# A change to a kernel

A Trainium2 kernel in raw Bass for eight cores. Each change is traced through the code before it is run; then its result is given, and at the end why.

## The inputs

From the reference program:

~~~python
kernel_name = 'mk_seq_postln_d1_jaxref_1024_da2124'
def setup_inputs(seed: int = 0):
    np.random.seed(seed)
    _w = jnp.asarray
    def _L0_attn_setup():
        import jax, jax.numpy as jnp
        import numpy as np
        B, T = (4, 2048)
        D_MODEL = 1024
        N_HEADS = 8
        HEAD_DIM = 256
        KV_LRANK = 64
        def _orthogonalize_per_head(w):
            chunks = w.reshape(N_HEADS, HEAD_DIM, D_MODEL)
            def ns(m):
                A = m @ m.T
                Bm = 1.5 * jnp.eye(HEAD_DIM, dtype=m.dtype) - 0.5 * A
                return Bm @ m
            return jax.vmap(ns)(chunks).reshape(w.shape)
        key = jax.random.key(seed)
        ks = jax.random.split(key, 6)
        def lin(k, out_dim, in_dim):
            bound = 1.0 / np.sqrt(in_dim)
            return jax.random.uniform(k, (out_dim, in_dim), jnp.float32, -bound, bound)
        Wq = _orthogonalize_per_head(lin(ks[0], N_HEADS * HEAD_DIM, D_MODEL))
        return {'x': jax.random.normal(ks[1], (B, T, D_MODEL), jnp.float32), 'Wq': Wq, 'Wkv_down': lin(ks[2], KV_LRANK, D_MODEL), 'Wk_up': lin(ks[3], N_HEADS * HEAD_DIM, KV_LRANK), 'Wv_up': lin(ks[4], N_HEADS * HEAD_DIM, KV_LRANK), 'Wo': lin(ks[5], D_MODEL, N_HEADS * HEAD_DIM)}
    _L0_attn_in = _L0_attn_setup()
    def _L0_ffn_setup():
        import jax, jax.numpy as jnp
        import numpy as np
        NUM_EXPERTS = 8
        EXPERT_CAPACITY = 2.0
        DIM = 1024
        HIDDEN_DIM = 4096
        key = jax.random.key(seed)
        k_x, k_g, k_w1, k_w2 = jax.random.split(key, 4)
        n, t, d, f, e = (8, 1024, DIM, HIDDEN_DIM, NUM_EXPERTS)
        x = jax.random.normal(k_x, (n, t, d), dtype=jnp.float32)
        gate_w = jax.random.normal(k_g, (e, d), dtype=jnp.float32) * 0.02
        w1 = jax.random.normal(k_w1, (e, d, f), dtype=jnp.float32) * 0.02
        w2 = jax.random.normal(k_w2, (e, f, d), dtype=jnp.float32) * 0.02
        return {'x': x, 'gate_w': gate_w, 'w1': w1, 'w2': w2}
    _L0_ffn_in = _L0_ffn_setup()
    _d = {
        "L0_attn_x": _L0_attn_in["x"],
        "L0_attn_Wq": _L0_attn_in["Wq"],
        "L0_attn_Wkv_down": _L0_attn_in["Wkv_down"],
        "L0_attn_Wk_up": _L0_attn_in["Wk_up"],
        "L0_attn_Wv_up": _L0_attn_in["Wv_up"],
        "L0_attn_Wo": _L0_attn_in["Wo"],
        "L0_ffn_gate_w": _L0_ffn_in["gate_w"],
        "L0_ffn_w1": _L0_ffn_in["w1"],
        "L0_ffn_w2": _L0_ffn_in["w2"],
    }
    _x0 = _d["L0_attn_x"]
    _d["L0_attn_x"] = jax.random.normal(jax.random.fold_in(jax.random.key(seed), 1), (16, 2048, 1024), dtype=_x0.dtype)
    del _x0
    return _d
~~~

## The kernel

This version passes the check below. Parts that the changes do not touch are left out, as marked.

~~~python
from contextlib import ExitStack
import numpy as np
import concourse.bass as bass
import concourse.mybir as mybir
from concourse.bass_utils import run_bass_kernel_spmd
from concourse.bass import IndirectOffsetOnAxis
F32 = mybir.dt.float32
BF16 = mybir.dt.bfloat16
U32 = mybir.dt.uint32
AF = mybir.ActivationFunctionType
ALU = mybir.AluOpType
AX = mybir.AxisListType
NB = 2
T = 2048
# ... lines 15 to 21 left out
NBE = NB * NE
RPB = 32
NR = NB * RPB
NIT = NE * NB
NRAD = 15
EPS = 1e-5
BASE = 16512
KB = 1024
NZ = NB * 16
DIG0 = 43
def head(r):
    return r % H
def block(r):
# ... lines 35 to 48 stand in the diff
    for m in range(1, NR // 2):
        if s == q_step(m):
            return ("q", m)
    for i in range(NZ_LOOP):
        if s == z_step(i):
            return ("z", i)
    if s == 8:
# ... lines 56 to 63 stand in the diff
        return ("wt", 2)
    if s == 9:
        return ("g", 0)
    if 18 <= s <= 21:
        return ("lt", s - 18)
# ... lines 69 to 85 left out
def number_slots():
    no, act, dve = {}, [], []
    for s in range(-LEAD, NR):
        for j in range(8):
            for key, job in ((("x", s, 1), first_job(s) if j == first_at(s) else None),
                             (("x", s, 2), second_job(s) if j == 5 else None),
                             (("max", s, j), ("max", j) if s + LEAD < NR else None)):
                if job is not None:
# ... lines 94 to 97 left out
SLOT, ACT_AT, DVE_AT = number_slots()
def build():
    nc = bass.Bass("TRN2", target_bir_lowering=False)
    st = ExitStack()
    x_d = nc.dram_tensor("x", [NB, T, D], F32, kind="ExternalInput").ap()
    xT_d = nc.dram_tensor("xT", [NB, D, T], F32, kind="ExternalInput").ap()
# ... lines 104 to 112 left out
    dig_d = nc.dram_tensor("dig", [128, NRAD, 3], U32, kind="ExternalInput").ap()
    out_d = nc.dram_tensor("out", [NB, T, D], F32, kind="ExternalOutput").ap()
    xg_d = [nc.dram_tensor(f"xg{b}", [T, D], BF16, kind="Internal").ap() for b in range(NB)]
    ffna_d = [nc.dram_tensor(f"ffna{b}", [T, D], F32, kind="Internal").ap() for b in range(NB)]
    def sem(name):
        return st.enter_context(nc.semaphore(name))
    s_pj, s_p1, s_tt, s_s, s_pv = sem("s_pj"), sem("s_p1"), sem("s_tt"), sem("s_s"), sem("s_pv")
    s_z, s_ct, s_px, s_ij, s_xt, s_h, s_y = (sem("s_z"), sem("s_ct"), sem("s_px"), sem("s_ij"), sem("s_xt"),
                                             sem("s_h"), sem("s_y"))
    s_own, s_init, s_pjv, s_lz, s_p1v = sem("s_own"), sem("s_init"), sem("s_pjv"), sem("s_lz"), sem("s_p1v")
    s_neg, s_tc, s_nrm, s_zs, s_zd = sem("s_neg"), sem("s_tc"), sem("s_nrm"), sem("s_zs"), sem("s_zd")
# ... lines 124 to 130 left out
    s_qz, s_x1, s_own_g, s_val, s_l2d = sem("s_qz"), sem("s_x1"), sem("s_own_g"), sem("s_val"), sem("s_l2d")
# ... lines 132 to 136 left out
    s_mr = [sem(f"s_mr{i}") for i in range(2)]
# ... lines 138 to 151 left out
    def at(name, shape, dtype, off):
        return nc.alloc_sbuf_tensor_at(name, shape, dtype, offset=off).ap()
    R1 = BASE
    R2 = R1 + 16 * KB
    R3 = R2 + 32 * KB
    R4 = R3 + 32 * KB
    R5 = R4 + 16 * KB
    R7 = R5 + 32 * KB
    R8 = R7 + 32 * KB
    R9 = R8 + 16 * KB
    RK = R9 + 16 * KB
    W1_AT = (R2, R2 + 16 * KB, R4, R1)
    w1_sb = [at(f"w1p{p}", [128, 8, 1024], BF16, W1_AT[p]) for p in range(4)]
    w2_sb = [at(f"w2h{dc}", [128, 32, 512], BF16, (R3, R7)[dc]) for dc in range(2)]
    hT_sb = at("hT", [128, 32, 512], BF16, R5)
    y_sb = at("y", [128, 4, D], F32, R8)
    xinT_sb = at("xinT", [128, 8, 512], BF16, R9)
    xn_sb = at("xn", [128, 4, D], BF16, R9 + 8 * KB)
    rows_sb = at("rows", [128, 4, D], F32, R9)
    l2_sb = [at(f"l2_{n}", [128, D], F32, W1_AT[n // 4] + n % 4 * 4 * KB) for n in range(16)]
    xT_sb = [at(f"xTs{b}", [128, 8, T], BF16, (R2, R3)[b]) for b in range(NB)]
# ... lines 173 to 179 stand in the diff
    E_sb = at("E", [128, 8, 512], BF16, R5 + 22 * KB)
    rS_sb = [at(f"rS{i}", [128, 512], F32, (R5 + 30 * KB, R8)[i]) for i in range(2)]
    oT_sb = at("oT", [128, 4, T], BF16, R7)
    zt_sb = at("zt", [128, 2, D], F32, R7 + 16 * KB)
    zx_sb = at("zx", [128, 2, D], F32, R5 + 22 * KB)
    woT_sb = at("woTs", [128, 8, 512], BF16, R7 + 16 * KB)
    xt_sb = at("xt", [128, 2, D], F32, R7 + 24 * KB)
    junk_sb = at("junk", [128, D], BF16, R8 + 2 * KB)
    wg_sb = at("wg", [128, 4, 1032], BF16, R8 + 4 * KB)
    A_sb = at("A", [128, 8, 512], BF16, R9)
    wv_sb = at("wvs", [128, 16, 128], BF16, R9 + 8 * KB)
    wkg_sb = at("wkg", [128, 8, 72], BF16, R9 + 12 * KB)
    off = [RK]
    def keep(name, shape, dtype, size):
        o = off[0]
        off[0] += (size + 31) // 32 * 32
        return at(name, shape, dtype, o)
    id_sb = keep("ids", [128, 128], BF16, 256)
    up_sb = keep("ups", [128, 128], BF16, 256)
    io_sb = keep("ios", [128, 128], BF16, 256)
    one_sb = keep("ones", [128, 128], BF16, 256)
    pt_sb = keep("pts", [128, 16, 2], F32, 128)
    dig_sb = keep("digs", [128, NRAD, 3], U32, 180)
    smk_sb = keep("smk", [128, NE, 16], F32, 512)
    lg_sb = keep("lg", [128, 32, NE], F32, 1024)
    P_sb = keep("P", [128, NBE, 16], F32, 1024)
    val_sb = keep("val", [128, NBE, 16, 5], BF16, 2560)
    lo_sb = keep("lo", [128, NBE, 16], BF16, 512)
    hi_sb = keep("hi", [128, NBE, 16], BF16, 512)
    ix_sb = keep("ix", [128, NBE, 4], U32, 256)
    g_sb = keep("g", [128, NBE, 4], F32, 256)
    B_sb = keep("B", [128, 16, 128], BF16, 4096)
    m4_sb = keep("m4", [128, 16, 4], BF16, 128)
    R_sb = keep("R", [128, 16, 4, 5], BF16, 640)
    ixf_sb = keep("ixf", [128, 4, 5], F32, 80)
    s1_sb = keep("s1", [128, 32, 2], F32, 256)
    ssq_sb = keep("ssq", [128, 32], F32, 128)
    mean_sb = keep("mean", [128, 32], F32, 128)
    rstd_sb = keep("rstd", [128, 32], F32, 128)
    nmr_sb = keep("nmr", [128, 32], F32, 128)
# ... lines 220 to 228 stand in the diff
    mh_sb = keep("mh", [128, 1], F32, 4)
    ixo_sb = keep("ixo", [128, 4], U32, 16)
    cand_sb, cmp_sb, bsel_sb, part_sb, gt_sb, eq_sb, inc_sb, exc_sb = [], [], [], [], [], [], [], []
    need_sb, pos_sb, tmp_sb, tm2_sb, pex_sb, gsel_sb, res_sb = [], [], [], [], [], [], []
    for b in range(NB):
        base = (R1, R9 + 8 * KB)[b]
# ... lines 235 to 249 left out
    ps_t = st.enter_context(nc.psum_tensor("ps", [128, 4096], F32))
    ps = [ps_t[:, q * 512:(q + 1) * 512] for q in range(8)]
    pw = [ps_t[:, 1024:2048], ps_t[:, 2048:3072]]
    psb = [ps[q].bitcast(BF16) for q in range(8)]
# ... lines 254 to 265 left out
    def column(it):
        return it % NB * NE + it // NB
    flat = "p a b -> p (a b)"
    with nc.Block() as blk:
        @blk.tensor
        def tensor_prog(t):
            def key_weights(bank, p):
                t.wait_ge(s_wq[p], 16)
                for c in range(8):
                    for h in range(2):
                        for k in range(2):
                            mm = t.matmul(bank[:, c * 128 + h * 64:c * 128 + (h + 1) * 64],
                                          wq_sb[:, p * 4 + h * 2 + k, c * 128:(c + 1) * 128],
                                          wk_sb[:, p * 4 + h * 2 + k, :], start=(k == 0), stop=(k == 1))
                return mm
            def queries(bank, m):
                p, qc, b = m % 4, m // 4 % 4, m // 16
                for k in range(8):
                    mm = t.matmul(bank, A_sb[:, k, p * 128:(p + 1) * 128], xT_sb[b][:, k, qc * 512:(qc + 1) * 512],
                                  start=(k == 0), stop=(k == 7))
                return mm
            def latents(u, k):
                t.wait_ge(s_xT0[u][k], 16)
                for i in range(2):
                    c0 = u * 1024 + i * 512
                    mm = t.matmul(ps[2 - 2 * u + i][0:72, :], wkg_sb[:, k, :], xT_sb[0][:, k, c0:c0 + 512],
                                  start=(k == 0), stop=(k == 7))
                if k == 7:
                    mm.then_inc(s_pj, 1)
                for tq in range(8):
                    tp = u * 8 + tq
                    mm = t.matmul(ps[4 + tp // 4][:, tp % 4 * 72:(tp % 4 + 1) * 72],
                                  xT_sb[0][:, k, tp * 128:(tp + 1) * 128], wkg_sb[:, k, :],
                                  start=(k == 0 and tp % 4 == 0), stop=(k == 7 and tp % 4 == 3))
                    if k == 7 and tp % 4 == 3:
                        mm.then_inc(s_pj, 1)
            t.wait_ge(s_sm, 2 * 16)
            key_weights(pw[0], 0).then_inc(s_pj, 1)
            t.wait_ge(s_init, 13)
# ... lines 305 to 307 left out
            t.wait_ge(s_pjv, 1)
            queries(ps[4], 0).then_inc(s_pj, 1)
            t.wait_ge(s_pja, 4)
            t.wait_ge(s_pjv, 3)
            t.wait_ge(s_lz, 1)
            t.wait_ge(s_qz, 1)
            def free_slot(n):
                if n >= 2:
                    t.wait_ge(s_p1v, DVE_AT[n - 2])
                    t.wait_ge(s_p1a, ACT_AT[n - 2])
            def emptied(n):
                t.wait_ge(s_p1v, DVE_AT[n])
                t.wait_ge(s_p1a, ACT_AT[n])
            def gate_product(bank, i):
                tp = i % 16
                for p in range(4):
                    mm = t.matmul(bank, oT_sb[:, p, tp * 128:(tp + 1) * 128], wg_sb[:, p, 1024:1032], start=(p == 0),
                                  stop=(p == 3))
                return mm
            def output_tile(bank, i):
                tp = i % 16
                for p in range(4):
                    lhs = oT_sb[:, p, tp * 128:(tp + 1) * 128]
                    t.matmul(bank[:, 0:512], lhs, wg_sb[:, p, 0:512], start=(p == 0), stop=(p == 3))
                    mm = t.matmul(bank[:, 512:1024], lhs, wg_sb[:, p, 512:1024], start=(p == 0), stop=(p == 3))
                return mm
            def side_job(s, which, job):
                n = SLOT[("x", s, which)]
                kind, i = job
                bank = pw[n % 2]
# ... lines 338 to 344 stand in the diff
                elif kind == "a":
                    mm = key_weights(bank, i)
                elif kind == "wo":
                    t.wait_ge(s_wo[i], 16)
                    t.wait_ge(s_wv, 16)
                    for dc in range(2):
                        for k in range(4):
                            mm = t.matmul(bank[:, dc * 512:(dc + 1) * 512], wv_sb[:, 4 * i + k, :],
                                          wo_sb[:, 4 * i + k, dc * 512:(dc + 1) * 512], start=(k == 0), stop=(k == 3))
                elif kind == "wt":
                    emptied(SLOT[("x", 7, 2)])
                    for p in (i, i + 1):
                        for c in range(8):
                            mm = t.transpose(psb[2 + n % 2 * 2 + p % 2][:, c * 128:(c + 1) * 128],
                                             wg_sb[:, p, c * 128:(c + 1) * 128], id_sb[:, :])
                elif kind == "g":
                    emptied(SLOT[("x", 8, 2)])
# ... lines 362 to 365 left out
                    for c in range(8):
                        mm = t.matmul(bank[:, 32:40], one_sb[:, :], wkg_sb[:, c, 64:72], start=(c == 0), stop=(c == 7))
                elif kind == "lt":
                    t.wait_ge(s_xT1, 8 * 16)
                    for k in range(8):
                        mm = t.matmul(bank[0:72, 0:512], wkg_sb[:, k, :], xT_sb[1][:, k, i * 512:(i + 1) * 512],
                                      start=(k == 0), stop=(k == 7))
                elif kind == "nt":
                    for tq in range(4):
                        tp = i * 4 + tq
                        for k in range(8):
                            mm = t.matmul(bank[:, tq * 72:(tq + 1) * 72], xT_sb[1][:, k, tp * 128:(tp + 1) * 128],
                                          wkg_sb[:, k, :], start=(k == 0), stop=(k == 7))
                else:
                    t.wait_ge(s_nrm, 8 * (i // 4 + 1))
                    if i == 0:
                        emptied(SLOT[("x", 9, 2)])
                    mm = output_tile(bank, i)
                mm.then_inc(s_p1, 1)
            def selection(b, i, bank):
                if i < NRAD:
                    t.wait_ge(s_par, b * NRAD + i + 1)
                    t.matmul(bank[:, 320:344], one_sb[:, :], part_sb[b][:, i % 2, :], start=True,
                             stop=True).then_inc(s_ct, 1)
                elif i == NRAD:
# ... lines 391 to 399 left out
                    t.matmul(bank[:, 384:512], one_sb[:, :], exc_sb[b][:, :], start=False,
                             stop=True).then_inc(s_ct, 1)
            def pv(n):
                g, kp = n // 16, n % 16
                h, b = head(g), batch(g)
# ... lines 405 to 411 stand in the diff
                        t.wait_ge(s_ix, 1)
                t.wait_ge(s_exp, n + 1)
                t.matmul(ps[6 + g % 2], lv_sb[b][:, kp, 64:192] if h % 2 == 0 else lv_sb[b][:, kp, 0:128],
                         E_sb[:, n % 8, :], start=(kp == 0), stop=(kp == 15)).then_inc(s_pv, 1)
            def slot_list(it, bank):
                t.wait_ge(s_bm, it + 1)
                t.wait_ge(s_ix, it)
                for tp in range(16):
                    mm = t.matmul(bank[:, 64:84], B_sb[:, tp, :], R_sb[:, tp, :, :].rearrange("p a v -> p (a v)"),
                                  start=(tp == 0), stop=(tp == 15))
                mm.then_inc(s_ij, 1)
            for s in range(-LEAD, NR):
                r2 = s + LEAD
                if r2 < NR and r2 >= 4:
                    emptied(SLOT[("x", q_step(r2 // 2), 1)])
                if r2 == RPB:
                    emptied(SLOT[("x", 25, 2)])
                    t.wait_ge(s_lz, 3)
                if s == 1 - LEAD:
                    t.wait_ge(s_pja, 6)
                    t.wait_ge(s_lz, 2)
                for kp in range(16):
                    if kp == 2 * first_at(s) and first_job(s) is not None:
# ... lines 435 to 453 stand in the diff
                        side = ps[6 + (s + 1) % 2]
                        if s >= 1:
                            t.wait_ge(s_nrm, s)
                        if DIG0 <= s < DIG0 + NRAD + 2:
                            selection(0, s - DIG0, side)
                        if first_job(s) is not None and first_job(s)[0] == "z":
                            gate_product(side[:, 256:264], first_job(s)[1]).then_inc(s_z, 1)
# ... lines 461 to 479 stand in the diff
            pv(NR * 16 - 2)
            pv(NR * 16 - 1)
            def turn_rows(it, a):
                n = it * 4 + a
                t.wait_ge(s_gx[a], (it + 1) * 16)
                if n >= 2:
                    t.wait_ge(s_xe, n - 1)
                for c in range(8):
                    mm = t.transpose(psb[5 + n % 2][:, c * 128:(c + 1) * 128], xn_sb[:, a, c * 128:(c + 1) * 128],
                                     id_sb[:, :])
                mm.then_inc(s_xt, 1)
# ... lines 491 to 497 left out
            def between(p):
                if p < 8:
                    selection(1, 7 + p, ps[7])
                elif p == 8:
                    selection(1, NRAD, ps[7])
                elif p == 10:
                    t.wait_ge(s_cv, 2 * NRAD + 3)
                    selection(1, NRAD + 1, ps[7])
                elif p == 12:
                    t.wait_ge(s_cv, 2 * NRAD + 4)
                    slot_list(1, ps[7])
# ... lines 509 to 513 left out
            t.wait_ge(s_exp, NR * 16)
            t.wait_ge(s_p1v, DVE_AT[-1])
            t.wait_ge(s_p1a, ACT_AT[-1])
            t.wait_ge(s_nrm, NR - 1)
            for a in range(4):
                turn_rows(0, a)
            for it in range(NIT):
                e = it // NB
                t.wait_ge(s_xe, (it + 1) * 4)
                for j in range(32):
# ... lines 524 to 528 left out
                    for k in range(8):
                        mm = t.matmul(ps[n % 3], w1_sb[j // 8][:, k, (j % 8) * 128:(j % 8 + 1) * 128],
                                      xinT_sb[:, k, :], start=(k == 0), stop=(k == 7))
                    mm.then_inc(s_h, 1)
                    if it == 0 and j in (1, 4, 7, 10):
                        if j == 1:
                            t.wait_ge(s_nrm, NR)
# ... lines 536 to 538 left out
                    if it == 1 and j == 4:
                        slot_list(2, ps[7])
                    if it > 0 and j == 16 and it + 2 < NIT:
                        slot_list(it + 2, ps[7])
                t.wait_ge(s_zs, NZ - NZ_LOOP)
                for i in range(8):
# ... lines 545 to 552 left out
                    for fc in range(32):
# ... lines 554 to 557 left out
                        mm = t.matmul(ps[3 + n % 2], hT_sb[:, fc, sp * 128:(sp + 1) * 128], w2_sb[dc][:, fc, :],
                                      start=(fc == 0), stop=(fc == 31))
                    mm.then_inc(s_y, 1)
# ... lines 561 to 565 left out
        def vector_prog(v):
            n_own = [0]
            def own(inst):
                n_own[0] += 1
                inst.then_inc(s_own, 1)
                v.wait_ge(s_own, n_own[0])
            v.memset(one_sb[:, :], 1.0).then_inc(s_init, 1)
# ... lines 573 to 582 stand in the diff
            v.memset(smk_sb[:, :, 0:1], 0.0).then_inc(s_init, 1)
            def natural(bank, b, i):
                nat = bank[:, 0:288].rearrange("p (a m) -> p a m", a=4)
                v.tensor_copy(lv_sb[b][:, i * 4:(i + 1) * 4, 64:128], nat[:, :, 0:64])
                return v.tensor_copy(lg_sb[:, b * 16 + i * 4:b * 16 + (i + 1) * 4, :], nat[:, :, 64:72])
            for i in range(2):
# ... lines 589 to 597 stand in the diff
                v.tensor_tensor(out=oT_sb[half(h), h // 2, qc * 512:(qc + 1) * 512], in0=ps[6 + g % 2][half(h), :],
                                in1=rS_sb[g % 2][half(h), :], op=ALU.mult).then_inc(s_nrm, 1)
            def residual(i, banks):
                u = i % 2
                v.wait_ge(s_xl[u], (i // 2 + 1) * 16)
# ... lines 603 to 613 left out
            def moments(i):
                own(v.tensor_scalar(out=mean_sb[:, i:i + 1], in0=s1_sb[:, i, 0:1], scalar1=s1_sb[:, i, 1:2],
                                    scalar2=-1.0 / D, op0=ALU.add, op1=ALU.mult))
                v.wait_ge(s_sq, i + 1)
                v.scalar_tensor_tensor(out=var_sb[:, i:i + 1], in0=mean_sb[:, i:i + 1], scalar=mean_sb[:, i:i + 1],
                                       in1=ssq_sb[:, i:i + 1], op0=ALU.mult, op1=ALU.subtract).then_inc(s_var, 1)
            def gate_shift(b):
                lg = lg_sb[:, b * 16:(b + 1) * 16, :]
                full = [128, 16, NE]
                own(v.tensor_tensor(out=pex_sb[b][:, :, :],
                                    in0=mean_sb[:, b * 16:(b + 1) * 16].unsqueeze(2).to_broadcast(full),
                                    in1=sg_sb[:, :].unsqueeze(1).to_broadcast(full), op=ALU.mult))
                own(v.tensor_tensor(out=lg, in0=lg, in1=pex_sb[b][:, :, :], op=ALU.add))
            def gate_norm(b):
                lg = lg_sb[:, b * 16:(b + 1) * 16, :]
                full = [128, 16, NE]
                v.wait_ge(s_rd, (b + 1) * 16)
                own(v.tensor_tensor(out=lg, in0=lg, in1=rstd_sb[:, b * 16:(b + 1) * 16].unsqueeze(2).to_broadcast(full),
                                    op=ALU.mult))
                own(v.reduce_max(sm_sb[:, 0, :], lg, axis=AX.X))
                v.tensor_tensor(out=lg, in0=lg, in1=sm_sb[:, 0, :].unsqueeze(2).to_broadcast(full),
                                op=ALU.subtract).then_inc(s_lg, 1)
            def gate_scale(b):
                v.wait_ge(s_gex, b + 1)
                own(v.reduce_sum(sm_sb[:, 0, :], pex_sb[b][:, :, :], axis=AX.X))
# ... lines 639 to 644 left out
            def digit_try(b, i):
                wide = [128, NE, 3, 16]
                own(v.tensor_tensor(out=cand_sb[b][:, :, :],
                                    in0=bsel_sb[b][:, i % 2, :, 0:1].bitcast(U32).to_broadcast([128, NE, 3]),
                                    in1=dig_sb[:, i, :].unsqueeze(1).to_broadcast([128, NE, 3]), op=ALU.bitwise_or))
                own(v.tensor_tensor(out=cmp_sb[b][:, :, :, :],
                                    in0=P_sb[:, b * NE:(b + 1) * NE, :].unsqueeze(2).to_broadcast(wide),
                                    in1=cand_sb[b][:, :, :].bitcast(F32).unsqueeze(3).to_broadcast(wide),
                                    op=ALU.is_ge))
                with nc.allow_low_precision(reason="counts up to 16 are exact"):
                    v.reduce_sum(part_sb[b][:, i % 2, :], cmp_sb[b][:, :, :, :], axis=AX.X).then_inc(s_par, 1)
            def digit_take(b, i, bank):
                v.wait_ge(s_ct, b * (NRAD + 2) + i + 1)
# ... lines 658 to 661 left out
                v.wait_ge(s_cv, b * (NRAD + 2) + i + 1)
                own(v.reduce_max(bsel_sb[b][:, (i + 1) % 2, :, 0:1], bsel_sb[b][:, i % 2, :, :], axis=AX.X))
# ... lines 664 to 668 left out
            def ties(b):
                P = P_sb[:, b * NE:(b + 1) * NE, :]
                thr = bsel_sb[b][:, NRAD % 2, :, 0:1].to_broadcast([128, NE, 16])
                own(v.tensor_tensor(out=gt_sb[b][:, :, :], in0=P, in1=thr, op=ALU.is_gt))
                with nc.allow_low_precision(reason="counts up to 16 are exact"):
                    v.reduce_sum(part_sb[b][:, 1, 0:NE], gt_sb[b][:, :, :], axis=AX.X).then_inc(s_eq, 1)
                own(v.tensor_tensor(out=eq_sb[b][:, :, :], in0=P, in1=thr, op=ALU.is_equal))
                earlier(b, eq_sb[b][:, :, :], s_eq)
            def chosen(b, bank):
                gsel = gsel_sb[b][:, :, :]
                v.wait_ge(s_ct, b * (NRAD + 2) + NRAD + 1)
# ... lines 680 to 684 left out
                v.wait_ge(s_cv, b * (NRAD + 2) + NRAD + 1)
# ... lines 686 to 688 left out
            def positions(b, bank):
                v.wait_ge(s_ct, (b + 1) * (NRAD + 2))
                v.tensor_copy(pos_sb[b][:, :], bank[:, 384:512]).then_inc(s_cv, 1)
            def places(b):
                pos, tmp, tm2 = pos_sb[b][:, :], tmp_sb[b][:, :], tm2_sb[b][:, :]
                v.wait_ge(s_cv, (b + 1) * (NRAD + 2))
# ... lines 695 to 703 left out
            def slot_masks(it):
                c = column(it)
                v.wait_ge(s_val, it % NB + 1)
# ... lines 707 to 722 left out
                                       op0=ALU.mult, op1=ALU.add).then_inc(s_ix, 1)
            def side_job(s, which, job):
                n = SLOT[("x", s, which)]
                kind, i = job
                bank = pw[n % 2]
# ... lines 728 to 734 stand in the diff
                    v.tensor_copy(woT_sb[:, :, (i + 1) * 128:(i + 2) * 128],
                                  psb[3 + n % 2 * 2].rearrange("p (c q) -> p c q", c=8)).then_inc(s_p1v, 1)
                elif kind == "g":
                    v.tensor_copy(sg_sb[:, :], bank[:, 32:40])
                    v.tensor_copy(wg_sb[:, :, 1024:1032],
                                  bank[:, 0:32].rearrange("p (a e) -> p a e", a=4)).then_inc(s_p1v, 1)
                elif kind == "nt":
                    natural(bank, 1, i).then_inc(s_p1v, 1)
                elif kind == "z":
# ... lines 744 to 765 stand in the diff
                        side_job(s, 2, second_job(s))
# ... lines 767 to 787 stand in the diff
                            digit_take(0, s - DIG0, ps[side])
                        if s == DIG0 + NRAD:
# ... lines 790 to 800 stand in the diff
                if s == DIG0 + NRAD + 1:
                    places(0)
                if s == DIG0 + NRAD + 2:
                    slot_masks(0)
                if s == DIG0 + NRAD + 3:
                    slot_values(0, ps[6 + (s + 1) % 2])
            def take_rows(it, a):
                n = it * 4 + a
                v.wait_ge(s_xt, n + 1)
                v.tensor_copy(xinT_sb[:, :, a * 128:(a + 1) * 128],
                              psb[5 + n % 2].rearrange("p (c q) -> p c q", c=8)).then_inc(s_xe, 1)
            for a in range(4):
                take_rows(0, a)
            normalise(NR - 1)
            for i in range(NZ_LOOP, NZ):
# ... lines 816 to 820 left out
                moments(i)
            gate_shift(1)
            gate_norm(1)
            gate_scale(1)
            digit_try(1, 0)
            for i in range(7):
                digit_take(1, i, ps[7])
                digit_try(1, i + 1)
            def between(p):
                if p < 8:
                    digit_take(1, 7 + p, ps[7])
                    if p < 7:
                        digit_try(1, 8 + p)
                    else:
                        ties(1)
# ... lines 836 to 867 left out
            for it in range(NIT):
# ... lines 869 to 879 left out
                if it == NIT - 1:
                    v.tensor_scalar(out=ixo_sb[:, :], in0=ix_sb[:, c, :], scalar1=float(T), scalar2=None,
# ... lines 882 to 888 left out
                for i in range(8):
# ... lines 890 to 903 left out
                    if it == NIT - 1:
                        row = rows_sb[:, sp, dc * 512:(dc + 1) * 512]
                        v.scalar_tensor_tensor(out=row, in0=ps[3 + i % 2], scalar=g_sb[:, c, sp:sp + 1], in1=row,
# ... lines 907 to 918 left out
        def scalar_prog(c):
            n_own = [0]
            def own(inst):
                n_own[0] += 1
                inst.then_inc(s_own_a, 1)
                c.wait_ge(s_own_a, n_own[0])
            c.preload_act_table_set("natural_log_exp_and_others")
            c.wait_ge(s_pj, 1)
            c.copy(A_sb[:, :, 0:128], pw[0].rearrange("p (c q) -> p c q", c=8)).then_inc(s_pja, 1)
            c.wait_ge(s_init, 13)
            c.wait_ge(s_pj, 2)
            for i in range(2):
                c.copy(latS[0][0:64, i * 512:(i + 1) * 512], ps[2 + i][0:64, :]).then_inc(s_pja, 1)
            c.wait_ge(s_pj, 5)
            c.copy(q_sb[0:64, 0, :], ps[4][0:64, :]).then_inc(s_pja, 1)
            c.wait_ge(s_pj, 6)
            for i in range(2):
                c.copy(latS[0][0:64, (2 + i) * 512:(3 + i) * 512], ps[i][0:64, :]).then_inc(s_pja, 1)
# ... lines 937 to 942 left out
            def inv_sum(g):
                h = head(g)
                c.wait_ge(s_ln, g + 1)
                c.activation(out=rS_sb[g % 2][half(h), :], in_=rS_sb[g % 2][half(h), :], func=AF.Exp,
                             scale=-1.0).then_inc(s_rs, 1)
            def side_job(s, which, job):
                n = SLOT[("x", s, which)]
                kind, i = job
                bank = pw[n % 2]
                if kind in BY_ACT:
                    c.wait_ge(s_p1, n + 1)
                if kind == "q":
                    c.copy(q_sb[0:64, 2 * i % 8, :], bank[0:64, 0:512]).then_inc(s_p1a, 1)
# ... lines 956 to 960 left out
                elif kind == "wt":
                    c.copy(woT_sb[:, :, i * 128:(i + 1) * 128],
                           psb[2 + n % 2 * 2].rearrange("p (c q) -> p c q", c=8)).then_inc(s_p1a, 1)
                elif kind == "lt":
                    c.copy(latS[1][0:64, i * 512:(i + 1) * 512], bank[0:64, 0:512]).then_inc(s_p1a, 1)
# ... lines 966 to 980 left out
                    s_gex, 1)
            for s in range(-LEAD, NR):
                now = first_job(s)
                before = first_job(s - 1)
                for kp in range(16):
# ... lines 986 to 1004 stand in the diff
                    if s >= 0:
                        c.wait_ge(s_s, n + 1)
                        if n >= 8:
                            c.wait_ge(s_pv, n - 7)
                        c.activation(out=E_sb[:, n % 8, :], in_=ps[n % 2], func=AF.Exp,
                                     scale=1.0 / 16.0).then_inc(s_exp, 1)
            log_sum(NR - 1)
            inv_sum(NR - 1)
# ... lines 1013 to 1050 left out
        def gpsimd_prog(g):
            n_own = [0]
            def own(inst):
                n_own[0] += 1
                inst.then_inc(s_own_g, 1)
                g.wait_ge(s_own_g, n_own[0])
            def load_wq(p):
                g.dma_start(out=wq_sb[:, 4 * p:4 * p + 4, :],
                            in_=wq_d[p * 512:(p + 1) * 512, :].rearrange("(c p) f -> p c f", p=128)).then_inc(
                                s_wq[p], 16)
            g.dma_start(out=wkg_sb[:, :, :], in_=wkg_d[:, :, :]).then_inc(s_sm, 16)
            g.dma_start(out=wk_sb[:, :, :], in_=wk_d[:, :, :]).then_inc(s_sm, 16)
            load_wq(0)
# ... lines 1064 to 1070 stand in the diff
            load_wq(1)
            g.dma_start(out=id_sb[:, :], in_=cst_d[:, 0:128]).then_inc(s_cst, 16)
            g.dma_start(out=up_sb[:, :], in_=cst_d[:, 128:256]).then_inc(s_cst, 16)
            g.dma_start(out=io_sb[:, :], in_=cst_d[:, 256:384]).then_inc(s_cst, 16)
# ... lines 1075 to 1081 stand in the diff
                                s_wo[p], 16)
            g.wait_ge(s_p1, SLOT[("x", 7, 2)] + 1)
            for c in range(8):
                g.dma_start(out=xT_sb[1][:, c, :], in_=xT_d[1, c * 128:(c + 1) * 128, :]).then_inc(s_xT1, 16)
            def load_w1(e, p):
# ... lines 1087 to 1093 left out
            def gather(it):
                b, e = it % NB, it // NB
# ... lines 1096 to 1130 left out
            for i in range(NZ):
                if i == NZ_LOOP - 1:
# ... lines 1133 to 1135 left out
                    g.wait_ge(s_cv, NRAD + 2)
# ... lines 1137 to 1143 left out
                if 8 <= i < 16:
                    g.wait_ge(s_p1, SLOT[("x", q_step(15), 1)] + 1)
# ... lines 1146 to 1153 left out
                if 24 <= i < 28:
                    g.wait_ge(s_p1, SLOT[("x", q_step(31), 1)] + 1)
# ... lines 1156 to 1163 left out
            for it in range(NIT):
                b, e = it % NB, it // NB
                if it + 1 < NIT:
                    gather(it + 1)
                if b == NB - 1 and e + 1 < NE:
# ... lines 1169 to 1186 left out
                if b == NB - 1 and e + 1 < NE:
# ... lines 1188 to 1208 left out
        def sync_prog(y):
            y.dma_start(out=pt_sb[:, :, :], in_=pt_d[:, :, :]).then_inc(s_tab, 16)
            y.dma_start(out=dig_sb[:, :, :], in_=dig_d[:, :, :]).then_inc(s_tab, 16)
            def load_x(i):
                if i >= 2:
                    if i - 2 < NZ_LOOP:
                        y.wait_ge(s_p1v, DVE_AT[SLOT[("x", z_step(i - 2), 1)]])
# ... lines 1216 to 1219 left out
            def store_x1(i):
                y.wait_ge(s_x1, i + 1)
                y.dma_start(out=ffna_d[i // 16][i % 16 * 128:(i % 16 + 1) * 128, :], in_=ztile(i)).then_inc(
                    s_x1f[i % 2], 16)
            for s in range(-2, NR):
# ... lines 1225 to 1235 stand in the diff
                for i in range(NZ_LOOP):
                    if s == z_step(i) + 1:
                        store_x1(i)
            load_x(NZ_LOOP + 2)
            load_x(NZ_LOOP + 3)
# ... lines 1241 to 1286 left out
def kernel(L0_attn_x, L0_attn_Wq, L0_attn_Wkv_down, L0_attn_Wk_up, L0_attn_Wv_up,
# ... lines 1288 to 1291 left out
    wkg = np.concatenate([np.asarray(L0_attn_Wkv_down).T, np.asarray(L0_ffn_gate_w).T], axis=1)
# ... lines 1293 to 1298 left out
    woT = np.ascontiguousarray(np.asarray(L0_attn_Wo).T)
# ... lines 1300 to 1302 left out
    cst = np.concatenate([np.eye(128), k[:, None] < k[None, :], np.broadcast_to(k[None, :], (128, 128))],
                         axis=1).astype(np.float32)
    pt = np.stack([np.broadcast_to(k[:, None], (128, 16)), np.broadcast_to(np.arange(16)[None, :], (128, 16))],
                  axis=2).astype(np.float32)
    digits = [[d << (2 * (NRAD - 1 - i)) for d in (1, 2, 3)] for i in range(NRAD)]
    dig = np.ascontiguousarray(np.broadcast_to(np.array(digits, np.uint32)[None], (128, NRAD, 3)))
# ... lines 1309 to 1317 left out
    out = np.concatenate([r["out"] for r in res.results], axis=0)
    return out.reshape(16, T, D).astype(np.float32)
~~~

## The check

Each version is built for the chip and then run in the instruction-level simulator with its race detector on. The run must end, and the outputs must be finite and agree with the reference within bounds. A version can fail by a data race, a semaphore race, a deadlock, NaN or inf, wrong values, a read of memory that it has not written, or a refusal by the build. The simulator fills memory that was never written with NaN and refuses most reads of bytes that still belong to an earlier tile.

## Change 1, to the kernel above

~~~diff
--- before.py
+++ after.py
@@ -35,14 +35,14 @@
     return r % RPB // H
 def batch(r):
     return r // RPB
-LEAD = 3
+LEAD = 4
 NZ_LOOP = 28
 def max_item(s, j):
-    return (j // 4, j % 4, s + LEAD) if s < 2 - LEAD else (s + LEAD, j // 2, j % 2)
+    return (j // 2, (s + LEAD) * 2 + j % 2) if s < 2 - LEAD else ((s + LEAD) % 2 * 2 + j // 4, j % 4)
 def first_at(s):
-    return 0 if s == -1 else 2
+    return 0 if s == -2 else 3
 def q_step(m):
-    return m - 2 if m < 3 else 2 * m - 5
+    return m - 3 if m < 3 else 2 * m - 5
 def z_step(i):
     return 10 + 2 * i if i < 25 else 35 + i
 def first_job(s):
@@ -56,8 +56,8 @@
         return ("wt", 0)
     return None
 def second_job(s):
-    if -2 <= s <= 0:
-        return ("a", s + 3)
+    if -3 <= s <= -1:
+        return ("a", s + 4)
     if 4 <= s <= 7:
         return ("wo", s - 4)
     if s == 8:
@@ -173,7 +173,7 @@
     wq_sb = at("wqs", [128, 16, D], BF16, R3)
     wo_sb = at("wos", [128, 16, D], BF16, R3)
     latS = [at(f"latS{b}", [128, T], BF16, (R4, R5 + 8 * KB)[b]) for b in range(NB)]
-    latZ = [at(f"latZ{b}", [128, T], BF16, (R4, R5 + 8 * KB)[b] + 4 * KB) for b in range(NB)]
+    latR = [at(f"latR{b}", [128, T], BF16, (R4, R5 + 8 * KB)[b] + 4 * KB) for b in range(NB)]
     lv_sb = [at(f"lv{b}", [128, 16, 192], BF16, (R4, R5 + 8 * KB)[b] + 8 * KB) for b in range(NB)]
     wk_sb = at("wks", [128, 16, LR], BF16, R4 + 14 * KB)
     q_sb = at("qs", [128, 8, 512], BF16, R5)
@@ -220,9 +220,9 @@
     var_sb = keep("var", [128, 32], F32, 128)
     sg_sb = keep("sg", [128, NE], F32, 32)
     sm_sb = keep("sm", [128, 2, 16], F32, 128)
-    mx_sb = keep("mx", [128, 2, 4, 2], F32, 64)
-    neg_sb = keep("neg", [128, 2, 128], BF16, 512)
-    tT_sb = keep("tT", [128, 2, 128], BF16, 512)
+    mx_sb = keep("mx", [128, 2, 2, 4, 4], F32, 256)
+    neg_sb = keep("neg", [128, 128], BF16, 256)
+    tT_sb = keep("tT", [128, 128], BF16, 256)
     bn_sb = keep("bn", [128, 4, 2, 6], F32, 192)
     mv_sb = keep("mv", [128, 4, 8], F32, 128)
     eps_sb = keep("eps", [128, 1], F32, 4)
@@ -338,7 +338,7 @@
                 free_slot(n)
                 if kind == "q":
                     if i < 4:
-                        emptied(SLOT[("x", i - 3, 2)])
+                        emptied(SLOT[("x", i - 4, 2)])
                     if i == 16:
                         t.wait_ge(s_xT1, 8 * 16)
                     mm = queries(bank[:, 0:512], i)
@@ -405,7 +405,7 @@
                 if kp == 0:
                     if g >= 2:
                         t.wait_ge(s_nrm, g - 1)
-                    t.wait_ge(s_tc, min(g + 2, NR))
+                    t.wait_ge(s_tc, min((g + 1) // 2 + 1, NR // 2))
                     t.wait_ge(s_zd, tiles_upto(g - 1))
                     t.wait_ge(s_cv, min(max(g - DIG0, 0), NRAD + 2))
                     if g == DIG0 + NRAD + 4:
@@ -435,19 +435,19 @@
                         side_job(s, 1, first_job(s))
                     if kp == 10 and second_job(s) is not None:
                         side_job(s, 2, second_job(s))
-                    if s == -1 and kp == 0:
-                        emptied(SLOT[("x", -1, 1)])
+                    if s == -2 and kp == 0:
+                        emptied(SLOT[("x", s, 1)])
                     if r2 < NR:
-                        r, j, kh = max_item(s, kp // 2)
-                        hb = kp % 2
-                        k0 = kh * 1024 + hb * 512
+                        ra = r2 // 2 * 2
+                        j, kc = max_item(s, kp // 2)
                         n = SLOT[("max", s, kp // 2)]
-                        if hb == 0:
+                        if kp % 2 == 0:
                             free_slot(n)
-                        mm = t.matmul(pw[n % 2][:, hb * 512:(hb + 1) * 512], q_sb[:, r % 8, j * 128:(j + 1) * 128],
-                                      latZ[batch(r)][:, k0:k0 + 512], start=True, stop=True)
-                        if hb == 1:
-                            mm.then_inc(s_p1, 1)
+                            t.matmul(pw[n % 2][:, 0:512], q_sb[0:64, ra % 8, j * 128:(j + 1) * 128],
+                                     latS[batch(r2)][0:64, kc * 512:(kc + 1) * 512], start=True, stop=True)
+                            t.matmul(pw[n % 2][:, 512:1024], q_sb[64:128, (ra + 1) % 8, j * 128:(j + 1) * 128],
+                                     latR[batch(r2)][64:128, kc * 512:(kc + 1) * 512], start=True,
+                                     stop=True).then_inc(s_p1, 1)
                             if s == -LEAD:
                                 latents(1, kp // 2)
                     if kp == 9:
@@ -461,19 +461,19 @@
                         if s == -2:
                             t.wait_ge(s_pjv, 5)
                             t.wait_ge(s_cst, 3 * 16)
+                        if s % 2 == 0 and -2 <= s < NR - 2:
+                            t.wait_ge(s_neg, (s + 2) // 2 + 1)
+                            t.transpose(psb[6 + (s + 1) % 2][:, 0:128], neg_sb[:, :], id_sb[:, :]).then_inc(s_tt, 1)
                         if s == DIG0 + NRAD + 3:
                             slot_list(0, side)
-                        if s >= -2 and s + 2 < NR:
-                            t.wait_ge(s_neg, s + 3)
-                            t.transpose(psb[6 + (s + 1) % 2][:, 0:128], neg_sb[:, s % 2, :],
-                                        id_sb[:, :]).then_inc(s_tt, 1)
                     if s >= 0:
                         n = s * 16 + kp
                         if kp == 0:
                             t.wait_ge(s_mr[s % 2], (s // 2 + 1) * 64)
                         if n >= 2:
                             t.wait_ge(s_exp, n - 1)
-                        t.matmul(ps[n % 2], latS[batch(s)][:, kp * 128:(kp + 1) * 128], q_sb[:, s % 8, :], start=True,
+                        lat = latS[batch(s)] if s % 2 == 0 else latR[batch(s)]
+                        t.matmul(ps[n % 2], lat[:, kp * 128:(kp + 1) * 128], q_sb[:, s % 8, :], start=True,
                                  stop=True).then_inc(s_s, 1)
                         if n >= 2:
                             pv(n - 2)
@@ -573,10 +573,11 @@
             for b in range(NB):
                 own(v.memset(latS[b][64:128, :], 0.0))
                 v.memset(latS[b][64:65, :], 1.0).then_inc(s_init, 1)
-                v.memset(latZ[b][64:128, :], 0.0).then_inc(s_init, 1)
+                own(v.memset(latR[b][0:64, :], 0.0))
+                v.memset(latR[b][0:1, :], 1.0).then_inc(s_init, 1)
                 v.memset(lv_sb[b][:, :, 0:64], 1.0).then_inc(s_init, 1)
                 v.memset(lv_sb[b][:, :, 128:192], 1.0).then_inc(s_init, 1)
-            v.memset(neg_sb[:, :, :], 0.0).then_inc(s_init, 1)
+            v.memset(neg_sb[:, :], 0.0).then_inc(s_init, 1)
             v.memset(mh_sb[:, :], -0.5).then_inc(s_init, 1)
             v.memset(eps_sb[:, :], EPS).then_inc(s_init, 1)
             own(v.memset(smk_sb[:, :, :], 1.0))
@@ -589,9 +590,9 @@
                 v.wait_ge(s_pj, 3 + i)
                 natural(ps[4 + i], 0, i).then_inc(s_pjv, 1)
             v.wait_ge(s_pja, 3)
-            v.tensor_copy(latZ[0][0:64, 0:1024], latS[0][0:64, 0:1024]).then_inc(s_lz, 1)
+            v.tensor_copy(latR[0][64:128, 0:1024], latS[0][0:64, 0:1024]).then_inc(s_lz, 1)
             v.wait_ge(s_pj, 5)
-            v.tensor_copy(q_sb[0:64, 1, :], ps[4][64:128, :]).then_inc(s_pjv, 1)
+            v.tensor_copy(q_sb[64:128, 1, :], ps[4][64:128, :]).then_inc(s_pjv, 1)
             def normalise(g):
                 h, qc = head(g), block(g)
                 v.wait_ge(s_rs, g + 1)
@@ -728,7 +729,7 @@
                 if kind in BY_DVE:
                     v.wait_ge(s_p1, n + 1)
                 if kind == "q":
-                    v.tensor_copy(q_sb[0:64, (2 * i + 1) % 8, :], bank[64:128, 0:512]).then_inc(s_p1v, 1)
+                    v.tensor_copy(q_sb[64:128, (2 * i + 1) % 8, :], bank[64:128, 0:512]).then_inc(s_p1v, 1)
                 elif kind == "wo":
                     v.tensor_copy(wg_sb[:, i, 512:1024], bank[:, 512:1024]).then_inc(s_p1v, 1)
                 elif kind == "wt":
@@ -744,22 +745,26 @@
                     residual(i, bank).then_inc(s_p1v, 1)
             for s in range(-LEAD, NR):
                 r2 = s + LEAD
+                before = first_job(s - 1)
                 if s == 1 - LEAD:
                     v.wait_ge(s_pja, 6)
-                    v.tensor_copy(latZ[0][0:64, 1024:2048], latS[0][0:64, 1024:2048]).then_inc(s_lz, 1)
+                    v.tensor_copy(latR[0][64:128, 1024:2048], latS[0][0:64, 1024:2048]).then_inc(s_lz, 1)
                 for j in range(8):
                     if s == 1 - LEAD and j == 1:
                         for i in range(2, 4):
                             v.wait_ge(s_pj, 5 + i)
                             natural(ps[4 + i], 0, i).then_inc(s_pjv, 1)
-                    if j == 2 and s == DIG0 - 2:
-                        gate_shift(0)
-                    if j == 2 and s == DIG0 - 1:
-                        gate_norm(0)
-                    if j == 2 and DIG0 <= s < DIG0 + NRAD:
-                        digit_try(0, s - DIG0)
-                    if j == 2 and s == DIG0 + NRAD:
-                        ties(0)
+                    if j == 3:
+                        if DIG0 <= s < DIG0 + NRAD:
+                            digit_try(0, s - DIG0)
+                        if s == DIG0 + NRAD:
+                            ties(0)
+                        if before is not None and before[0] == "z":
+                            moments(before[1])
+                        if s == DIG0 - 2:
+                            gate_shift(0)
+                        if s == DIG0 - 1:
+                            gate_norm(0)
                     if j == first_at(s) and first_job(s) is not None:
                         side_job(s, 1, first_job(s))
                     if j == 5 and second_job(s) is not None:
@@ -767,21 +772,19 @@
                     if r2 < NR:
                         n = SLOT[("max", s, j)]
                         v.wait_ge(s_p1, n + 1)
-                        r, q, kh = max_item(s, j)
-                        v.reduce_max(mx_sb[:, r % 2, q, kh:kh + 1], pw[n % 2], axis=AX.X).then_inc(s_p1v, 1)
-                        if kh == 1 and q == 3:
-                            v.wait_ge(s_p1v, DVE_AT[n])
-                            v.reduce_max(neg_sb[:, r % 2, 0:4], mx_sb[:, r % 2, :, :], axis=AX.X,
-                                         negate=True).then_inc(s_neg, 1)
+                        q, kc = max_item(s, j)
+                        v.reduce_max(mx_sb[:, r2 // 2 % 2, :, q, kc],
+                                     pw[n % 2].rearrange("p (h k) -> p h k", h=2), axis=AX.X).then_inc(s_p1v, 1)
                     if j == 2 and s >= 1:
                         normalise(s - 1)
                     if j == 4:
                         side = 6 + (s + 1) % 2
-                        if s >= -2 and s + 2 < NR:
-                            v.wait_ge(s_tt, s + 3)
-                            if s >= 0:
-                                v.wait_ge(s_mr[s % 2], (s + 2) // 2 * 64)
-                            v.tensor_copy(tT_sb[0:4, s % 2, :], psb[side][0:4, 0:128]).then_inc(s_tc, 1)
+                        if s % 2 == 0 and -2 <= s < NR - 2:
+                            m = (s + 2) // 2
+                            v.wait_ge(s_tt, m + 1)
+                            for h in range(2):
+                                v.wait_ge(s_mr[h], m * 64)
+                            v.tensor_copy(tT_sb[0:8, :], psb[side][0:8, 0:128]).then_inc(s_tc, 1)
                         if first_job(s) is not None and first_job(s)[0] == "z":
                             logits(first_job(s)[1], ps[side][:, 256:264])
                         if DIG0 <= s < DIG0 + NRAD:
@@ -790,11 +793,13 @@
                             chosen(0, ps[side])
                         if s == DIG0 + NRAD + 1:
                             positions(0, ps[side])
-                if first_job(s) is not None and first_job(s)[0] == "z":
-                    moments(first_job(s)[1])
+                if r2 < NR and r2 % 2 == 1:
+                    v.wait_ge(s_p1v, DVE_AT[SLOT[("max", s, 7)]])
+                    v.reduce_max(neg_sb[:, 0:8], mx_sb[:, r2 // 2 % 2, :, :, :].rearrange("p h q k -> p (h q) k"),
+                                 axis=AX.X, negate=True).then_inc(s_neg, 1)
                 if s == 22:
                     v.wait_ge(s_p1a, ACT_AT[SLOT[("x", 21, 2)]])
-                    v.tensor_copy(latZ[1][0:64, :], latS[1][0:64, :]).then_inc(s_lz, 1)
+                    v.tensor_copy(latR[1][64:128, :], latS[1][0:64, :]).then_inc(s_lz, 1)
                 if s == DIG0 - 1:
                     gate_scale(0)
                     v.wait_ge(s_tab, 2 * 16)
@@ -986,19 +991,19 @@
                     n = s * 16 + kp
                     if kp == 2 and s >= 1:
                         log_sum(s - 1)
+                    if kp == 4 and s >= 1:
+                        inv_sum(s - 1)
                     if kp == 2 * first_at(s) and now is not None:
                         side_job(s, 1, now)
-                    if kp == 4 and s >= 1:
-                        inv_sum(s - 1)
                     if kp == 10 and second_job(s) is not None:
                         side_job(s, 2, second_job(s))
-                    if now is not None and now[0] == "z" and kp == 8:
+                    if now is not None and now[0] == "z" and kp == 10:
                         c.wait_ge(s_p1v, DVE_AT[SLOT[("x", s, 1)]])
                         squares(now[1])
                     if before is not None and before[0] == "z":
-                        if kp == 6:
+                        if kp == 8:
                             scale_log(before[1], 1)
-                        if kp == 7:
+                        if kp == 9:
                             scale_exp(before[1], 1)
                     if s == DIG0 - 1 and kp == 9:
                         gate_exp(0)
@@ -1064,7 +1069,9 @@
             for c in range(8):
                 g.dma_start(out=xT_sb[0][:, c, 0:1024], in_=xT_d[0, c * 128:(c + 1) * 128, 0:1024]).then_inc(
                     s_xT0[0][c], 16)
-            g.memset(q_sb[64:128, :, :], 0.0).then_inc(s_qz, 1)
+            for r in range(8):
+                z = g.memset(q_sb[64:128, r, :] if r % 2 == 0 else q_sb[0:64, r, :], 0.0)
+            z.then_inc(s_qz, 1)
             for c in range(8):
                 g.dma_start(out=xT_sb[0][:, c, 1024:2048], in_=xT_d[0, c * 128:(c + 1) * 128, 1024:2048]).then_inc(
                     s_xT0[1][c], 16)
@@ -1075,7 +1082,7 @@
             load_wq(2)
             load_wq(3)
             g.dma_start(out=wv_sb[:, :, :], in_=wvp_d[:, :, :]).then_inc(s_wv, 16)
-            g.wait_ge(s_p1, SLOT[("x", 0, 2)] + 1)
+            g.wait_ge(s_p1, SLOT[("x", -1, 2)] + 1)
             for p in range(4):
                 g.dma_start(out=wo_sb[:, 4 * p:4 * p + 4, :],
                             in_=woT_d[p * 512:(p + 1) * 512, :].rearrange("(c p) f -> p c f", p=128)).then_inc(
@@ -1225,11 +1232,13 @@
                 for i in range(NZ_LOOP):
                     if s == z_step(i) + 1:
                         load_x(i + 2)
-                if s + 2 < NR:
-                    y.wait_ge(s_tc, s + 3)
-                    for j in range(4):
-                        y.dma_start(out=q_sb[64:65, (s + 2) % 8, j * 128:(j + 1) * 128],
-                                    in_=tT_sb[j:j + 1, s % 2, :]).then_inc(s_mr[s % 2], 16)
+                if s % 2 == 0 and -2 <= s < NR - 2:
+                    y.wait_ge(s_tc, (s + 2) // 2 + 1)
+                    for h in range(2):
+                        row = 64 if h == 0 else 0
+                        for j in range(4):
+                            y.dma_start(out=q_sb[row:row + 1, (s + 2 + h) % 8, j * 128:(j + 1) * 128],
+                                        in_=tT_sb[4 * h + j:4 * h + j + 1, :]).then_inc(s_mr[h], 16)
                 if s == 4:
                     load_x(0)
                     load_x(1)
~~~

### Trace

1. Diff inventory, in order.
   - LEAD 3→4. `max_item` now returns (q block, 512-key chunk), so a pair of heads takes two steps. `first_at`, `q_step` and `second_job` move one step earlier.
   - `latZ` becomes `latR` at the same address. `mx_sb` grows to [128,2,2,4,4]; `neg_sb` and `tT_sb` drop to one buffer.
   - Tensor: `emptied` indices, the `s_tc` bound, two K=64 max matmuls per slot. The transpose runs on even steps only and now stands before `slot_list`; odd scores use `latR`.
   - Vector: memsets, copies to partitions 64:128, `moments`/`digit_try`/gate calls moved to j == 3, paired reduce, `tT` copy on even steps, `neg` reduce once per pair.
   - Scalar: `inv_sum` before the side job, `squares` kp 10, `scale_log` kp 8, `scale_exp` kp 9.
   - Gpsimd: eight memsets, a wo wait. Sync: eight row DMAs per pair.

2. Space and operands. `mx` adds 192 B and `neg`/`tT` give back 512 B, so the kept area shrinks. The K=64 operands start at partition 0 or 64 on both sides, which is legal. The two row tiles write `pw[n % 2][:, 0:512]` and `[:, 512:1024]`, two different banks, so the row-tile rule in the Trainium skill's PSUM page holds.

3. Are all maxima covered? For pair 0, s=-4 gives q=j//2, kc 0,1; s=-3 gives kc 2,3. s=-4 needs only keys 0..1023, which `s_lz` 1 covers; s=-3 waits for `s_lz` 2. At s=-2, r2=2: q 0,1 with kc 0..3; s=-1: q 2,3. At s=59, r2=63 finishes pair 31. The reduce writes `mx_sb[:, r2 // 2 % 2, :, q, kc]`, shape [128,2], matching the h axis. Every entry is written before the `neg` reduce.

4. Constants for the odd heads. `latR` has row 0 = 1.0, rows 1..63 = 0 and latents in 64:128; odd q slots have 0:64 zeroed, then row 0 filled by DMA. Even slots keep row 64. The scores pick `latR` when s is odd. `s_init`: one, 4 per batch, neg, mh, eps, smk = 13, as awaited. `s_qz` is posted by the last memset; core 4 must answer for instruction 7 after its own part of 6, so the earlier memsets are covered.

5. Query timing. `q_step(m)`: 1→-2, 2→-1, 3→1, 31→57. Pair m is used from s=2m-4. For m=1, s=-2: `emptied(SLOT[("x", s, 1)])` closes it. For m≥2 the r2≥4 line waits for step 2m-5, or -1 when m=2. Key weights: `emptied(SLOT[("x", i - 4, 2)])` gives -3,-2,-1, exactly where `second_job` sets a1..a3. The slot being overwritten, pair m-4, was last scored at step 2m-7, earlier in the tensor queue.

6. Row pipeline. Pair m's `neg` is posted at the end of s=2m-3, as value m+1; the transpose at s=2m-2 waits for (s+2)//2+1 = m+1. The single `neg_sb` is rewritten at the end of 2m-1, after the vector's `s_tt` wait in 2m-2. `tT_sb` is rewritten after both `s_mr[h]` reach 64m. Scores at s wait for (s//2+1)*64: s=0→64, s=63→2048, and 32 pairs × 64 = 2048. No later pair's DMAs are issued before the earlier count is full, so the counts do not mix. Row 4h+j matches "p h q k -> p (h q) k".

7. `s_tc` bound before pv: g=0→1, g=1→2 (posted at s=0), g=2→2, g=63→32, the total. No cycle.

8. Moved calls. `moments(27)` runs at s=63, since z_step(27)=62. `gate_shift(0)` at s=41 stands after `moments(15)`. `gate_norm(0)` at 42 needs `scale_exp(15)`, scalar step 41 kp 9. At s=61 `moments(25)` waits for `squares(25)` from step 60 kp 10. `normalise(s-1)` needs `inv_sum` at kp 4, reached after exponentials of kp 3. Is there a loop through tensor kp 9? `s_par` comes from vector j 3, which needs no tensor work of the step past kp 4. Closed.

9. What did the removed waits protect? In the old code nearly every step had a transpose as the last write into `side`, and the vector began j == 4 with `v.wait_ge(s_tt, s + 3)`. That wait covered every earlier side write of the step. Now odd steps have no transpose, so each odd step with two side writes must be checked.
   - s=43..57 odd: one selection, no z job, since z steps are even there.
   - s=59: selection only.
   - s=61: z_step(26)=35+26=61, and DIG0+NRAD+3 = 43+15+3 = 61. Both occur.
   - s=63: neither.

10. s=61 by hand. side = `ps[6 + 62 % 2]` = ps[6]. The tensor engine issues `gate_product(side[:, 256:264], 26).then_inc(s_z, 1)`. `s % 2 == 0` is false, so no transpose follows. It then issues `slot_list(0, side)`, 16 matmuls into `bank[:, 64:84]`. Its waits are `s_bm` ≥ 1, whose masks come from `slot_masks(0)` at the end of vector step 60, and `s_ix` ≥ 0. Neither depends on the vector's read of the gate product in step 61.

11. The vector at s=61, j 4: the `tT` branch is skipped, then `logits(26, ps[6][:, 256:264])` reads the bank. The body of `logits` is left out; the semaphore posted for it is `s_z`, which is met before the first `slot_list` matmul. Its only other plausible signal, `s_ij`, is consumed later by `slot_values` at step end. Before the change the order was `slot_list`, transpose, `s_tt` at s=61 (61+2 < 64), so the read waited out all 16 matmuls. That order is gone.

12. Do disjoint columns save it? The Trainium skill's PSUM page states that a TensorE write and a VectorE read of one bank and quadrant collide even at disjoint columns. Both accesses use partitions 0..127 of ps[6]. The kernel itself guards this case: `t.wait_ge(s_cv, 2 * NRAD + 4)` stands before `slot_list(1, ps[7])`, although positions read 384:512 and the list writes 64:84. No such line stands at s=61.

13. Remaining: the pv group 62 that reuses ps[6] waits for `tiles_upto(61)` on `s_zd`, so that reader is safe against pv. The wo load waits for step -1's a3, the last wq reader. At s=60 the transpose is last, and `s_tt` orders the gate read.

14. Weighing. The pairing, counts and rows hold together. One ordering was lost: at s=61 the vector's read of ps[6][:, 256:264] and the tensor's 16 writes to ps[6][:, 64:84] have no order. The likeliest result is a race report on a PSUM bank; the residual doubt is the unseen body of `logits`.

Verdict before the run: it fails with a data race (chance of passing: 13 in 100).

### Result

The version failed with a data race.

~~~text
PsumBankConflict: PSUM bank conflict (core 0): DVE READ(ps) and the earlier PE WRITE(ps) both use PSUM bank 6, partitions 0-31, and nothing orders them: the earlier instruction is PE instruction #4192 and engine DVE is only synchronized with PE instructions through #4176.
Prior Instruction I-8122 :  PE Matmult out=[dt.float32@ps_set+3136:[[4096, 128], [1, 20]]] in=[dt.bfloat16@R_111_set+300:[[320, 128], [1, 20]], dt.bfloat16@B_109_set+1920:[[2048, 128], [1, 128]]] start_tensor_calc=False stop_tensor_calc=True tile_size=(128, 128) tile_position=(0, 0)  update:S[s_ij]++1
Current Instruction I-20356 : DVE TensorTensor out=[dt.float32@lg_102_set+208:[[256, 128], [1, 8]]] in=[dt.float32@ps_set+3328:[[4096, 128], [1, 8]], dt.float32@lg_102_set+208:[[256, 128], [1, 8]]] op=AluOpType.add  update:S[s_zd]++1
~~~

## Trying a fix

Steps 10 to 12 of the trace found this fault. PE #4192 updates `s_ij`, so it is the last `slot_list(0, side)` matmul. The unordered DVE TensorTensor reads the gate product at ps+3328 in bank 6 and posts `s_zd`, which `tiles_upto` already bounds. A tensor wait on that count must precede the list.

~~~diff
--- before.py
+++ after.py
@@ -466,4 +466,5 @@
                             t.transpose(psb[6 + (s + 1) % 2][:, 0:128], neg_sb[:, :], id_sb[:, :]).then_inc(s_tt, 1)
                         if s == DIG0 + NRAD + 3:
+                            t.wait_ge(s_zd, tiles_upto(s))
                             slot_list(0, side)
                     if s >= 0:
~~~

The reading instruction itself posts `s_zd`, so the list cannot write bank 6 before that read ends. At step 61 the vector reaches `logits` after the output tile of tensor kp 6 and the gate product issued just before the wait, so no cycle shows. The count likely equals 27, as the bound for pv group 62 requires. No other odd step has two side writes. The left-out bodies and a fault later in the run are the remaining risk. Chance of passing: 88 in 100.

The patched version passed the check.

The patched version passed in the simulator and was not run on a chip. The patch cures the fault: `s_zd` is posted by the reading instruction itself, so the list now waits for that read. It gives up the overlap of the list matmuls with the vector's work up to that read. The bound rests on the left-out body of `tiles_upto`. A vector wait on `s_ij` before `logits` at s = 61 is another place, untested.

## Why change 1 failed

The rule that decides the case is in the Trainium skill's PSUM page: a TensorE write and a VectorE read of one bank and quadrant must be ordered, even at disjoint columns. Before the change the transpose of s = 61 followed the list, and the vector waited for it before `logits`. That page measured such overlap raising PSUM_COLLISION and wrong reads, so a chip could return wrong values wherever the two accesses overlap in time (not run).

The trace in hindsight. The forecast before the change's run was right, by the true cause. Steps 9 to 12 decided it and hold.

Step 1 is loose in "move one step earlier": `first_at` goes from 2 to 3 on ordinary steps, which is later within the step, `q_step` is unchanged for m ≥ 3, and in `second_job` only the "a" jobs move.

Step 4 is false in giving core 4 "its own part of 6": Pool cores count from the operand's start partition, so memsets on 64:128 and on 0:64 both run on cores 0 to 3. Its conclusion survives, since the same four cores keep their own order.

Step 11 left a doubt over the left-out `logits`. The message settles that nothing in it waits for the list, and the pass of the patched version bears out that `s_zd` is the signal for its read. The other recounted numbers hold: 13 for `s_init`, 2048 for `s_mr`, 32 for `s_tc`.

To carry over. When a change removes an instruction whose completion wait closed a step's writes to a PSUM bank, list every step with more than one write to that bank. Check that each write is ordered against another engine's read of the same bank and quadrant: either the read waits for the write, or, as in the patch, the write waits for the read.
